# A change to a kernel

A Trainium2 kernel in raw Bass. Each change is traced through the code before it is run; then its result is given, and at the end why.

## The inputs

From the reference program:

~~~python
kernel_name = 'mk_xattn_ffn_d4_seqx_r4_5e1ba7'
~~~

The reference program's inputs, by name, type and shape:

~~~text
x: float32 [4, 1024, 256]
ctx_1024: float32 [4, 64, 256]
mask_BxSxS2_fk0: float32 [4, 1024, 64]
L0_ffn_centroids: float32 [8, 256]
L0_ffn_ln_g: float32 [256]
L0_ffn_ln_b: float32 [256]
L0_ffn_w1: float32 [8, 256, 1024]
L0_ffn_b1: float32 [8, 1024]
L0_ffn_w2: float32 [8, 1024, 256]
L0_ffn_b2: float32 [8, 256]
L1_xattn_Wq: float32 [256, 256]
L1_xattn_bq: float32 [256]
L1_xattn_Wk: float32 [256, 256]
L1_xattn_bk: float32 [256]
L1_xattn_Wv: float32 [256, 256]
L1_xattn_bv: float32 [256]
L1_xattn_Wo: float32 [256, 256]
L1_xattn_bo: float32 [256]
L1_ffn_Wr: float32 [256, 8]
L1_ffn_W1: float32 [8, 256, 1024]
L1_ffn_W2: float32 [8, 1024, 256]
L2_xattn_qkv_w: float32 [768, 256]
L2_xattn_qkv_b: float32 [768]
L2_xattn_sa_out_w: float32 [256, 256]
L2_xattn_sa_out_b: float32 [256]
L2_xattn_in_proj_w: float32 [768, 256]
L2_xattn_in_proj_b: float32 [768]
L2_xattn_mha_out_w: float32 [256, 256]
L2_xattn_mha_out_b: float32 [256]
L2_xattn_lin1_w: float32 [1024, 256]
L2_xattn_lin1_b: float32 [1024]
L2_xattn_lin2_w: float32 [256, 1024]
L2_xattn_lin2_b: float32 [256]
L2_xattn_ln1_g: float32 [256]
L2_xattn_ln1_b: float32 [256]
L2_xattn_ln2_g: float32 [256]
L2_xattn_ln2_b: float32 [256]
L2_xattn_ln3_g: float32 [256]
L2_xattn_ln3_b: float32 [256]
L2_ffn_weight: float32 [256, 256]
L2_ffn_gamma: float32 [256]
L2_ffn_beta: float32 [256]
L3_xattn_Wq: float32 [256, 256]
L3_xattn_bq: float32 [256]
L3_xattn_Wk: float32 [256, 256]
L3_xattn_bk: float32 [256]
L3_xattn_Wv: float32 [256, 256]
L3_xattn_bv: float32 [256]
L3_xattn_Wo: float32 [256, 256]
L3_xattn_bo: float32 [256]
L3_ffn_enc_W: float32 [256, 512]
L3_ffn_enc_b: float32 [512]
L3_ffn_s2c_W: float32 [512, 64]
L3_ffn_s2c_b: float32 [64]
L3_ffn_rW1: float32 [64, 64]
L3_ffn_rb1: float32 [64]
L3_ffn_rW2: float32 [64, 8]
L3_ffn_rb2: float32 [8]
L3_ffn_We1: float32 [8, 64, 256]
L3_ffn_be1: float32 [8, 256]
L3_ffn_We2: float32 [8, 256, 64]
L3_ffn_be2: float32 [8, 64]
L3_ffn_c2s_W: float32 [64, 512]
L3_ffn_c2s_b: float32 [512]
L3_ffn_dec_W: float32 [512, 256]
L3_ffn_dec_b: float32 [256]
L3_ffn_ln_g: float32 [256]
L3_ffn_ln_b: float32 [256]
~~~

## The kernel

This version passes the check below. Parts that the changes do not touch are left out, as marked.

~~~python
import numpy as np
import concourse.bass as bass
from concourse import mybir
from contextlib import ExitStack
FP32 = mybir.dt.float32
BF16 = mybir.dt.bfloat16
I32 = mybir.dt.int32
U32 = mybir.dt.uint32
ALU = mybir.AluOpType
ACT = mybir.ActivationFunctionType
AX = mybir.AxisListType.X
P = 128
B, S, D, KEYS = 4, 1024, 256, 64
T = B * S
TILES = T // P
TPB = S // P
DC = D // P
EXPERTS, F = 8, 1024
FC = F // P
LN_EPS = 1e-5
# ... lines 21 to 26 left out
def over_tiles(eng, body, lag, tiles=TILES):
    for u in range((tiles + lag + 1) // 2):
        body(u)
def wait_apart(nc, dve, sem, value, spare):
    at_least(dve, sem, value)
    if not isinstance(value, int):
        nc.vector.memset(spare, 0.0)
def at_least(eng, sem, value):
    if not (isinstance(value, int) and value <= 0):
        eng.wait_ge(sem, value)
def cols(t, w=D):
    return bass.ds(t * w, w)
def offsets(table):
    at, out = 0, {}
    for name, width in table:
        out[name] = (at, width)
        at += width
    return out, at
# ... lines 45 to 54 left out
ROWS = [(n, D) for n in ("ln_g0", "ln_b0", "bv1", "bo1", "bos2", "g1", "b1", "bv2", "bo2", "g2", "b2", "lin2_b",
# ... lines 56 to 64 left out
class Norm:
    def __init__(self, k, sb, sem, name):
        self.nc, self.neghalf, self.eps, self.spare = k.nc, k.neghalf, k.eps, k.spare
        self.st, self.mv, self.rstd = sb(name + "_st", [P, 12]), sb(name + "_mv", [P, 4]), sb(name + "_rstd", [P, 2])
        self.stats_done = sem(name + "_stats_done")
        self.rstd_done = sem(name + "_rstd_done")
        self.done = sem(name + "_done")
    def stats(self, dve, src, t, q):
        self.nc.vector.bn_stats(self.st[:, 6 * q:6 * q + 6], src).then_inc(self.stats_done, 1)
        wait_apart(self.nc, dve, self.stats_done, t * 2 + 1, self.spare)
        self.nc.vector.bn_aggr(self.mv[:, 2 * q:2 * q + 2], self.st[:, 6 * q:6 * q + 6]).then_inc(self.stats_done, 1)
    def power(self, pool, t, q):
        pool.wait_ge(self.stats_done, t * 2 + 2)
# ... lines 78 to 81 left out
        self.nc.gpsimd.tensor_tensor(self.rstd[:, q:q + 1], self.rstd[:, q:q + 1], self.neghalf,
                                     ALU.pow).then_inc(self.rstd_done, 1)
    def apply(self, dve, out, src, t, q):
        dve.wait_ge(self.rstd_done, t * 2 + 2)
        self.nc.vector.tensor_scalar(out, src, self.mv[:, 2 * q:2 * q + 1], self.rstd[:, q:q + 1],
                                     ALU.subtract, ALU.mult).then_inc(self.done, 1)
class Flip:
    def __init__(self, k, sem, name, bank):
        self.nc, self.ident, self.bank = k.nc, k.ident, bank
        self.turned, self.copied = sem(name + "_turned"), sem(name + "_copied")
    def turn(self, pe, src, t, pieces=DC):
        at_least(pe, self.copied, t)
        for c in range(pieces):
            last = self.nc.tensor.transpose(self.bank[:, c * P:(c + 1) * P], src(c), self.ident)
        last.then_inc(self.turned, 1)
    def copy(self, act, dst, t, pieces=DC):
        act.wait_ge(self.turned, t + 1)
        self.nc.scalar.activation(dst, self.bank[:, 0:pieces * P], ACT.Copy).then_inc(self.copied, 1)
def stage_tools(ctx, k, name):
    used = []
    def sb(n, shape, dtype=FP32):
        return ctx.enter_context(k.nc.sbuf_tensor(f"{name}_{n}", shape, dtype))
    def sem(n):
        used.append(k.nc.alloc_semaphore(f"{name}_{n}"))
        return used[-1]
    def clear():
        k.nc.clear_and_free_semaphores(used)
        k.nc.all_engine_barrier(sem_only=True)
    ctx.callback(clear)
    return sb, sem
# ... lines 112 to 117 stand in the diff
            if (at := lagged(u, par, lag, tiles)) is not None:
                step(*at)
GROUP = 256
GROUP0, GROUP1 = GROUP, 128
SORTED = T + (EXPERTS - 1) * GROUP1
def context_attention(k, rows, scores):
    nc, x, ps = k.nc, k.x, k.ps
    with ExitStack() as ctx:
        sb, sem = stage_tools(ctx, k, "ca")
        ln = Norm(k, sb, sem, "ln")
        h, hT = sb("h", [P, 2 * D]), sb("hT", [P, 2 * D])
# ... lines 129 to 132 left out
        flip = Flip(k, sem, "h", ps[0])
# ... lines 134 to 147 left out
        gain, shift = part_of(ROWS, k.rows, "ln_g0"), part_of(ROWS, k.rows, "ln_b0")
        centroids = k.part("centroids").rearrange("p (c e) -> p c e", c=DC)
        by_expert = scores[:, :].rearrange("p (e t) -> p e t", t=TILES)
        outer, inner = Norm(k, sb, sem, "outer"), Norm(k, sb, sem, "inner")
        n, nT = sb("n", [P, 2 * D]), sb("nT", [P, 2 * D])
        nflip = Flip(k, sem, "n", ps[1])
        rows_loaded = sem("rows_loaded")
        x_added = sem("x_added")
        affine = sem("affine")
# ... lines 157 to 160 left out
        with nc.Block() as block:
# ... lines 162 to 188 left out
            def _(pool):
# ... lines 190 to 199 left out
                def scale(t, q, _):
# ... lines 201 to 214 left out
            def _(dve):
# ... lines 216 to 219 left out
                def stats(t, q, _):
                    dve.wait_ge(tiles_loaded, t + 1)
                    ln.stats(dve, x[:, cols(t)], t, q)
                def apply(t, q, _):
                    at_least(dve, flip.turned, t - 1)
                    ln.apply(dve, h[:, q * D:(q + 1) * D], x[:, cols(t)], t, q)
# ... lines 226 to 247 left out
                def outer_stats(t, q, _):
                    wait_apart(nc, dve, x_done, t + 1, k.spare)
                    outer.stats(dve, x[:, cols(t)], t, q)
                def outer_apply(t, q, _):
                    outer.apply(dve, rows[:, cols(t)], x[:, cols(t)], t, q)
                    wait_apart(nc, dve, outer.done, t + 1, k.spare)
                    inner.stats(dve, rows[:, cols(t)], t, q)
                def inner_apply(t, q, _):
                    dve.wait_ge(x_added, t + 1)
                    at_least(dve, affine, t * 2 - 2)
                    at_least(dve, nflip.turned, t - 1)
                    at_least(dve, kept, t - 1)
                    inner.apply(dve, n[:, q * D:(q + 1) * D], rows[:, cols(t)], t, q)
# ... lines 261 to 325 left out
def flat(steps, tiles=TILES):
    for at in range(tiles + max(lag for lag, _ in steps)):
        for lag, step in steps:
            if 0 <= at - lag < tiles:
                step(at - lag, (at - lag) % 2, 0)
def head_attention(k, name, heads, table, buf, bq, bk, bv, bo, src, normalised, causal=False, loads=(), ahead=None, arrive=None):
    nc, ps, ident = k.nc, k.ps, k.ident
# ... lines 333 to 337 left out
    WIDE = heads * KEYS
    HALVES = WIDE // 512
    W = R + 2
    part = lambda n: part_of(table, buf, n).rearrange("p (c o) -> p c o", c=DC)
# ... lines 342 to 347 left out
    with ExitStack() as ctx:
        sb, sem = stage_tools(ctx, k, name)
# ... lines 350 to 355 left out
        hT, qT = sb("hT", [P, 2 * D]), sb("qT", [P, 2 * D])
# ... lines 357 to 360 left out
        ln = Norm(k, sb, sem, "ln") if normalised else None
        p_bank, hq_bank, mix_bank, o_bank = ps[G], ps[G + 1], ps[G + 2], ps[G + 3]
        flip, oflip = Flip(k, sem, "h", hq_bank), Flip(k, sem, "o", o_bank)
# ... lines 364 to 369 left out
        shifted = sem("shifted")
# ... lines 371 to 373 left out
        scaled = sem("scaled")
        projected = sem("projected")
        biased = sem("biased")
        added = sem("added")
        more_loaded = sem("more_loaded")
# ... lines 379 to 383 left out
        TURN = FIRST + (5 if ahead else 2)
        SCORE, MIX, OUT = TURN + 1, TURN + 2, TURN + 3
        KV = DC + 1 + B * DC + B + B + 1
        diagonal = ahead(k, sb, sem, src) if ahead else None
        arrival = arrive(k, sb, sem, src) if arrive else None
        with nc.Block() as block:
# ... lines 390 to 396 stand in the diff
                    arrival.load(sp)
            @block.tensor
            def _(pe):
                for m in range(DC):
                    for c in range(DC):
# ... lines 402 to 412 left out
                def turn_h(t, q, _):
                    at_least(pe, q_set, t * 2)
                    if normalised:
                        pe.wait_ge(ln.done, t + 1)
                        flip.turn(pe, lambda c: h[:, q * D + c * P:q * D + (c + 1) * P], t)
                    else:
                        pe.wait_ge(diagonal.affine, t * 2 + 2)
                        flip.turn(pe, lambda c: src[:, t * D + c * P:t * D + (c + 1) * P], t)
                def project_q(t, q, _):
                    pe.wait_ge(flip.copied, t + 1)
# ... lines 423 to 438 left out
                def turn_p(i):
                    def turn(t, q, _):
                        pe.wait_ge(exped, t + 1)
                        at_least(pe, p_copied, t * HALVES + i)
                        for j in range(4):
                            at = q * WIDE + i * 512 + j * P
                            last = nc.tensor.transpose(p_bank[:, j * P:(j + 1) * P], p[:, at:at + P], ident)
                        last.then_inc(p_turned, 1)
# ... lines 447 to 474 left out
            def _(pool):
                def power(t, q, _):
                    ln.power(pool, t, q)
# ... lines 478 to 543 left out
                def stats(t, q, _):
                    if arrival:
                        dve.wait_ge(arrival.added, t + 1)
                    ln.stats(dve, src[:, cols(t)], t, q)
                def apply(t, q, _):
                    at_least(dve, flip.turned, t - 1)
                    ln.apply(dve, h[:, q * D:(q + 1) * D], src[:, cols(t)], t, q)
# ... lines 551 to 576 left out
                    def copy(t, q, _):
                        act.wait_ge(p_turned, t * HALVES + i + 1)
                        at_least(act, mixed, t - 1)
                        at = q * WIDE + i * 512
                        nc.scalar.activation(pT[:, at:at + 512], p_bank[:, :], ACT.Copy).then_inc(p_copied, 1)
# ... lines 582 to 592 left out
def assigned_experts(k, scores):
    nc, ps, ident = k.nc, k.ps, k.ident
    NIB, ROUNDS = 15, 8
    SHARE = T // EXPERTS
    A = SHARE // P
    LO, HI = 32, 16
# ... lines 599 to 601 left out
        sb, sem = stage_tools(ctx, k, "ae")
# ... lines 603 to 609 left out
        equal, before = sb("equal", [P, TILES + 1], BF16), sb("before", [P, TILES + 1], BF16)
# ... lines 611 to 614 left out
        iota_i, iota, row_i, row = sb("iota_i", [P, LO], I32), sb("iota", [P, LO]), sb("row_i", [P, 1], I32), sb("row", [P, 1])
# ... lines 616 to 624 left out
        hid, res = sb("hid", [P, FC * SHARE]), sb("res", [P, A * D])
        b2 = sb("b2", [P, 2 * D])
# ... lines 627 to 635 left out
        turned, copied = sem("turned"), sem("copied")
        hid_made, hid_set = sem("hid_made"), sem("hid_set")
        res_made, res_copied, res_set = sem("res_made"), sem("res_copied"), sem("res_set")
# ... lines 639 to 808 left out
                def copy(e, c):
                    act.wait_ge(turned, e * DC + c + 1)
                    at_least(act, hid_made, e * FC)
                    nc.scalar.activation(rowsT[:, c * SHARE:(c + 1) * SHARE], turn_bank[:, :], ACT.Copy).then_inc(copied, 1)
# ... lines 813 to 841 left out
                def sums(e, r):
                    pe.wait_ge(counted, e * ROUNDS + r + 1)
                    nc.tensor.matmul(count_bank[:, 0:NIB], ones16[:, :], count[:, :], start=True, stop=True).then_inc(summed, 1)
# ... lines 845 to 933 left out
def place(k, rows, name, padded):
    nc, ps = k.nc, k.ps
    NG = SORTED // GROUP1
    HALF = (NG + 1) // 2
    with ExitStack() as ctx:
        sb, sem = stage_tools(ctx, k, name)
        PAD = TILES // 2
        bufs = [sb(f"scan{i}", [P, EXPERTS * (PAD + TILES)]) for i in range(2)]
        before, spread = sb("before", [P, EXPERTS * TILES]), sb("spread", [P, EXPERTS * TILES])
        totals, posf, base = sb("totals", [P, EXPERTS]), sb("posf", [P, TILES]), sb("base", [P, EXPERTS])
        size, sizei, at_or_past = sb("size", [P, EXPERTS]), sb("sizei", [P, EXPERTS], I32), sb("past", [P, 2 * HALF * 7])
        earlier = sb("earlier", [P, EXPERTS])
# ... lines 946 to 1007 left out
def expert_ffn(k, name, w1, w2, func, GROUP, tiles, sub, sets, biased):
    nc, ps, ident = k.nc, k.ps, k.ident
    A = GROUP // P
# ... lines 1011 to 1013 left out
        sb, sem = stage_tools(ctx, k, name)
        w1s, w2s = sb("w1", [P, sets * DC * F]), sb("w2", [P, sets * FC * D])
        rows, rowsT = sb("rows", [P, 2 * A * D]), sb("rowsT", [P, 2 * DC * GROUP])
        hid, res = sb("hid", [P, FC * GROUP]), sb("res", [P, 2 * A * D])
        b2 = sb("b2", [P, sets * D]) if biased else None
        b1, eb1, b1_set = sb("b1", [P, FC]), k.part("eb1"), sem("b1_set")
# ... lines 1020 to 1022 left out
        turned, copied = sem("turned"), sem("copied")
        hid_made, hid_set = sem("hid_made"), sem("hid_set")
        res_made, res_set = sem("res_made"), sem("res_set")
# ... lines 1026 to 1098 left out
                def copy(t, q, g, pair, gp, r):
                    act.wait_ge(turned, t + 1)
                    at_least(act, hid_made, (t - 1) * BLOCKS)
                    nc.scalar.activation(rowsT[:, q * DC * GROUP:(q + 1) * DC * GROUP], ps[0][:, 0:DC * GROUP],
                                         ACT.Copy).then_inc(copied, 1)
# ... lines 1104 to 1145 left out
    RING = 8
    with ExitStack() as ctx:
        sb, sem = stage_tools(ctx, k, name)
        got = sb("got", [P, RING * D])
        arrived = [sem(f"arrived{i}") for i in range(RING)]
        added = sem("added")
# ... lines 1152 to 1179 left out
def layer0(k):
    with ExitStack() as ctx:
        scores = ctx.enter_context(k.nc.sbuf_tensor("scores0", [P, EXPERTS * TILES], FP32))
        with ExitStack() as inner:
            rows = inner.enter_context(k.nc.sbuf_tensor("rows0", [P, TILES * D], FP32))
# ... lines 1185 to 1187 left out
    RING = 4
# ... lines 1189 to 1192 left out
        self.added = sem("results_added")
# ... lines 1194 to 1206 left out
    nc, x, ps = k.nc, k.x, k.ps
# ... lines 1208 to 1210 left out
        sb, sem = stage_tools(ctx, k, "r1")
        ln = Norm(k, sb, sem, "ln")
        h, hT = sb("h", [P, 2 * D]), sb("hT", [P, 2 * D])
        logits, best = sb("logits", [P, TILES * EXPERTS]), sb("best", [P, TILES * 8])
        same, seen, lead = sb("same", [P, EXPERTS * TILES]), sb("seen", [P, TILES]), sb("lead", [P, TILES])
        flip = Flip(k, sem, "h", ps[0])
# ... lines 1217 to 1221 left out
                def stats(t, q, _):
                    ln.stats(dve, x[:, cols(t)], t, q)
                def apply(t, q, _):
                    at_least(dve, flip.turned, t - 1)
                    at_least(dve, kept, t - 1)
                    ln.apply(dve, h[:, q * D:(q + 1) * D], x[:, cols(t)], t, q)
# ... lines 1228 to 1256 left out
                def copy(t, q, _):
                    at_least(act, scored, t - 1)
                    flip.copy(act, hT[:, q * D:(q + 1) * D], t)
# ... lines 1260 to 1268 left out
                def turn(t, q, _):
                    pe.wait_ge(ln.done, t + 1)
                    flip.turn(pe, lambda c: h[:, q * D + c * P:q * D + (c + 1) * P], t)
# ... lines 1272 to 1279 left out
def layer1_ffn(k):
    with ExitStack() as ctx:
        rows = ctx.enter_context(k.nc.sbuf_tensor("rows1", [P, TILES * D], FP32))
# ... lines 1283 to 1286 left out
class DiagonalAttention:
    def __init__(self, k, sb, sem, y):
        self.k, self.nc, self.y = k, k.nc, y
        part = lambda n: part_of(SEC2, k.sec2, n).rearrange("p (c o) -> p c o", c=DC)
        self.row = lambda n: part_of(ROWS, k.rows, n)
        self.vs, self.os = part("vs"), part("os")
        self.pre, self.post = Norm(k, sb, sem, "pre"), Norm(k, sb, sem, "post")
        self.h, self.hT, self.hb = sb("dh", [P, 2 * D]), sb("dhT", [P, 2 * D]), sb("dhb", [P, 2 * D])
# ... lines 1295 to 1297 left out
        self.flip = Flip(k, sem, "dh", self.turn_bank)
        self.folded, self.fold_copied, self.bias_set = sem("folded"), sem("fold_copied"), sem("bias_set")
        self.projected = sem("d_projected")
        self.biased, self.added = sem("d_biased"), sem("d_added")
        self.affine = sem("affine")
# ... lines 1303 to 1330 left out
    def stats(self, dve):
        return lambda t, q, _: self.pre.stats(dve, self.k.x[:, cols(t)], t, q)
    def pre_power(self, pool):
        return lambda t, q, _: self.pre.power(pool, t, q)
    def apply(self, dve):
        def step(t, q, _):
            at_least(dve, self.flip.turned, t - 1)
            at_least(dve, self.biased, t - 1)
            self.pre.apply(dve, self.h[:, q * D:(q + 1) * D], self.k.x[:, cols(t)], t, q)
        return step
    def bias(self, pool):
# ... lines 1342 to 1350 left out
    def turn(self, pe):
        def step(t, q, _):
            pe.wait_ge(self.pre.done, t + 1)
            self.flip.turn(pe, lambda c: self.h[:, q * D + c * P:q * D + (c + 1) * P], t)
        return step
    def copy(self, act):
        def step(t, q, _):
            at_least(act, self.projected, t - 1)
            self.flip.copy(act, self.hT[:, q * D:(q + 1) * D], t)
        return step
    def project(self, pe):
        def step(t, q, _):
            pe.wait_ge(self.flip.copied, t + 1)
# ... lines 1364 to 1367 left out
            last.then_inc(self.projected, 1)
        return step
    def add(self, dve):
        def step(t, q, _):
            dve.wait_ge(self.projected, t + 1)
            dve.wait_ge(self.biased, t + 1)
            self.nc.vector.tensor_tensor(self.y[:, cols(t)], self.out_bank, self.hb[:, q * D:(q + 1) * D],
                                         ALU.add).then_inc(self.added, 1)
            dve.wait_ge(self.added, t + 1)
            self.post.stats(dve, self.y[:, cols(t)], t, q)
        return step
    def post_power(self, pool):
        return lambda t, q, _: self.post.power(pool, t, q)
    def post_apply(self, dve):
        def step(t, q, _):
            at_least(dve, self.affine, t * 2 - 2)
            self.post.apply(dve, self.z[:, q * D:(q + 1) * D], self.y[:, cols(t)], t, q)
        return step
    def scale(self, pool):
        def step(t, q, _):
            part = self.z[:, q * D:(q + 1) * D]
            pool.wait_ge(self.post.done, t + 1)
            self.nc.gpsimd.tensor_tensor(part, part, self.row("g1"), ALU.mult).then_inc(self.affine, 1)
            pool.wait_ge(self.affine, t * 2 + 1)
            self.nc.gpsimd.tensor_tensor(self.y[:, cols(t)], part, self.row("b1"), ALU.add).then_inc(self.affine, 1)
        return step
def feed_forward(k, y, peak):
    nc, x, ps = k.nc, k.x, k.ps
    row = lambda n: part_of(ROWS, k.rows, n)
# ... lines 1397 to 1532 stand in the diff
    absw, keep, sign = sb("absw", [P, DC * D]), sb("keep", [P, DC * D]), sb("sign", [P, DC * D])
    sums, delta = sb("sums", [P, 2]), sb("delta", [P, 1])
    chain, asked, given = sem("chain"), sem("asked"), sem("given")
    def vector(dve):
        done = [0]
        def step(ins):
            done[0] += 1
            ins.then_inc(chain, 1)
            dve.wait_ge(chain, done[0])
        step(nc.vector.tensor_scalar(absw[:, :], w, -1.0, None, ALU.mult))
        step(nc.vector.tensor_tensor(absw[:, :], absw[:, :], w, ALU.max))
        nc.vector.tensor_reduce(sums[:, 0:1], absw[:, :], AX, ALU.add).then_inc(asked, 1)
        dve.wait_ge(given, 1)
        step(nc.vector.tensor_scalar(delta[:, :], ps[0][:, 0:1], 1.0 / (D * D), 0.7, ALU.mult, ALU.mult))
        step(nc.vector.tensor_scalar(keep[:, :], absw[:, :], delta[:, :], None, ALU.is_gt))
        step(nc.vector.tensor_tensor(absw[:, :], absw[:, :], keep[:, :], ALU.mult))
        step(nc.vector.tensor_reduce(sums[:, 0:1], absw[:, :], AX, ALU.add))
        nc.vector.tensor_reduce(sums[:, 1:2], keep[:, :], AX, ALU.add).then_inc(asked, 1)
        step(nc.vector.tensor_scalar(sign[:, :], w, 0.0, None, ALU.is_gt))
        step(nc.vector.tensor_scalar(absw[:, :], w, 0.0, None, ALU.is_lt))
        step(nc.vector.tensor_tensor(sign[:, :], sign[:, :], absw[:, :], ALU.subtract))
# ... lines 1554 to 1558 left out
    def tensor(pe):
        pe.wait_ge(asked, 1)
        nc.tensor.matmul(ps[0][:, 0:1], k.ones[:, :], sums[:, 0:1], start=True, stop=True).then_inc(given, 1)
        pe.wait_ge(asked, 2)
        nc.tensor.matmul(ps[0][:, 0:2], k.ones[:, :], sums[:, :], start=True, stop=True).then_inc(given, 1)
    return vector, tensor
def quantised_product(k, n_all, peak):
    nc, x, ps = k.nc, k.x, k.ps
    MAGIC = 1.5 * 2 ** 23
    QMAX = 127.0
    with ExitStack() as ctx:
        sb, sem = stage_tools(ctx, k, "qp")
        top, topT, scale = sb("top", [P, P]), sb("topT", [P, 1]), sb("scale", [P, 1])
# ... lines 1572 to 1574 left out
        with nc.Block() as block:
            @block.vector
            def _(dve):
                done = [0]
# ... lines 1579 to 1596 left out
        turned, copied, made, added = sem("turned"), sem("copied"), sem("made"), sem("added")
        turned_bank = ps[0][:, 0:P].bitcast(BF16)
        with nc.Block() as block:
            @block.vector
            def _(dve):
                def quantise(t, q, _):
                    part = n[:, q * D:(q + 1) * D]
                    at_least(dve, rounded, t * 3 - 3)
                    nc.vector.tensor_scalar(part, n_all[:, cols(t)], inv[:, :], MAGIC, ALU.mult, ALU.add).then_inc(rounded, 1)
# ... lines 1606 to 1610 left out
                def add(t, q, _):
                    dve.wait_ge(made, t + 1)
                    nc.vector.scalar_tensor_tensor(x[:, cols(t)], ps[1 + q][:, 0:D], out_scale[:, :], x[:, cols(t)],
                                                   ALU.mult, ALU.add).then_inc(added, 1)
                over_tiles(dve, lambda u: run_lagged(u, [(2, add), (0, quantise)]), 2)
            @block.scalar
            def _(act):
                def copy(t, q, _):
                    act.wait_ge(turned, t + 1)
                    at_least(act, made, t - 1)
                    nc.scalar.activation(wholeT[:, q * D:(q + 1) * D], turned_bank, ACT.Copy).then_inc(copied, 1)
                over_tiles(act, lambda u: run_lagged(u, [(0, copy)]), 0)
            @block.tensor
            def _(pe):
                def turn(t, q, _):
                    pe.wait_ge(rounded, t * 3 + 3)
                    at_least(pe, copied, t)
                    for c in range(DC):
                        last = nc.tensor.transpose(turned_bank[:, c * P:(c + 1) * P],
                                                   whole[:, q * D + c * P:q * D + (c + 1) * P], k.ident16[:, :])
                    last.then_inc(turned, 1)
                def product(t, q, _):
                    pe.wait_ge(copied, t + 1)
                    at_least(pe, added, t - 1)
                    for c in range(DC):
                        last = nc.tensor.matmul(ps[1 + q][:, 0:D], wholeT[:, q * D + c * P:q * D + (c + 1) * P],
                                                k.tern[:, c * D:(c + 1) * D], start=(c == 0), stop=(c == DC - 1))
                    last.then_inc(made, 1)
                over_tiles(pe, lambda u: run_lagged(u, [(0, turn), (0, product)]), 0)
def layer2(k):
# ... lines 1641 to 1647 stand in the diff
def gated_experts(k):
    nc, x, ps, ident = k.nc, k.x, k.ps, k.ident
    part3 = lambda n, c: part_of(SEC3, k.secA, n).rearrange("p (c o) -> p c o", c=c)
    part65 = lambda n: part_of(SEC65, k.sec65, n)
    row = lambda n: part_of(ROWS, k.rows, n)
# ... lines 1653 to 1655 left out
    at65, _ = offsets(SEC65)
    M, H, HC, E = 64, 512, 4, EXPERTS
    N, WIDE = 4, 4 * P
    STEPS = TILES // N
    PAIRS = E // 2
    with ExitStack() as ctx:
        sb, sem = stage_tools(ctx, k, "ge")
        st, mv, rstd = sb("st", [P, 6 * N]), sb("mv", [P, 2 * N]), sb("rstd", [P, N])
        post_st, post_mv, post_rstd = sb("post_st", [P, 6 * N]), sb("post_mv", [P, 2 * N]), sb("post_rstd", [P, N])
        h, hT = sb("h", [P, N * D]), sb("hT", [P, DC * WIDE])
        encT, contT, routeT = sb("encT", [P, HC * WIDE]), sb("contT", [P, WIDE]), sb("routeT", [M + 1, WIDE])
# ... lines 1667 to 1669 left out
        hid = k.sec2[:, 0:8 * WIDE]
# ... lines 1671 to 1681 left out
        turned, copied = sem("turned"), sem("copied")
# ... lines 1683 to 1686 left out
        gating, ranking, z_set, z_sig, gate_set = [sem(n) for n in ("gating", "ranking", "z_set", "z_sig", "gate_set")]
        gate_turned, gate_copied, gate_stored, gate_spread = [sem(n) for n in ("gate_turned", "gate_copied", "gate_stored",
                                                                             "gate_spread")]
        hid_made, even_set, odd_set = sem("hid_made"), sem("even_set"), sem("odd_set")
# ... lines 1691 to 1693 left out
        post_stats, post_rstd_set, post_applied = sem("post_stats"), sem("post_rstd_set"), sem("post_applied")
# ... lines 1695 to 1705 left out
        with nc.Block() as block:
# ... lines 1707 to 1734 left out
            def _(pe):
# ... lines 1736 to 1749 left out
                def turn(s, c):
# ... lines 1751 to 1855 left out
                def copy(s, c):
                    act.wait_ge(turned, s * DC + c + 1)
                    at_least(act, enc_made, s * HC)
                    nc.scalar.activation(hT[:, c * WIDE:(c + 1) * WIDE], side[:, :], ACT.Copy).then_inc(copied, 1)
# ... lines 1860 to 1934 left out
                def stats(s):
                    for i in range(N):
                        nc.vector.bn_stats(st[:, 6 * i:6 * i + 6], x[:, cols(tile(s, i))]).then_inc(pre_stats, 1)
                    at_least(dve, pre_rstd, s * 2)
                    for i in range(N):
                        dve.wait_ge(pre_stats, s * 2 * N + i + 1)
                        nc.vector.bn_aggr(mv[:, 2 * i:2 * i + 2], st[:, 6 * i:6 * i + 6]).then_inc(pre_stats, 1)
                def apply(s):
                    dve.wait_ge(pre_rstd, s * 2 + 2)
                    dve.wait_ge(pre_stats, (s + 1) * 2 * N)
                    at_least(dve, turned, s * DC)
                    for i in range(N):
                        nc.vector.tensor_scalar(h[:, i * D:(i + 1) * D], x[:, cols(tile(s, i))], mv[:, 2 * i:2 * i + 1],
                                                rstd[:, i:i + 1], ALU.subtract, ALU.mult).then_inc(applied, 1)
# ... lines 1949 to 2042 left out
            def _(pool):
                def power(s):
                    pool.wait_ge(pre_stats, (s + 1) * 2 * N)
                    at_least(pool, applied, s * N)
                    nc.gpsimd.tensor_tensor(rstd[:, :], mv[:, :].rearrange("p (i v) -> p i v", v=2)[:, :, 1],
                                            k.eps.to_broadcast([P, N]), ALU.add).then_inc(pre_rstd, 1)
                    pool.wait_ge(pre_rstd, s * 2 + 1)
                    nc.gpsimd.tensor_tensor(rstd[:, :], rstd[:, :], k.neghalf.to_broadcast([P, N]), ALU.pow).then_inc(pre_rstd, 1)
# ... lines 2051 to 2058 left out
                def finish(s):
                    for i in range(N):
# ... lines 2061 to 2065 left out
                        nc.gpsimd.tensor_tensor(part, part, row("ln_b3"), ALU.add).then_inc(finished, 1)
# ... lines 2067 to 2088 left out
def stages(k):
    layer0(k)
    head_attention(k, "h1", 16, SEC1, k.secA, "bq1", "bk1", "bv1", "bo1", k.x, True, causal=True, arrive=ArrivingResults)
# ... lines 2092 to 2094 left out
def build(nc, args, out):
    k = Kit()
    k.nc = nc
    (k.d_x, k.d_mask, k.d_sec0, k.d_sec1, k.d_sec2, k.d_sec3, k.d_sec65, k.d_rows,
# ... lines 2099 to 2103 left out
    with ExitStack() as ctx:
        sb = lambda n, s, d=FP32: ctx.enter_context(nc.sbuf_tensor(n, s, d))
        k.x = sb("x", [P, TILES * D])
        k.sec0 = sb("sec0", [P, offsets(SEC0)[1]])
        k.secA = sb("secA", [P, offsets(SEC3)[1]])
        k.sec2 = sb("sec2", [P, offsets(SEC2)[1]])
        k.sec65 = sb("sec65", [65, offsets(SEC65)[1]])
        k.rows = sb("rows", [P, offsets(ROWS)[1]])
# ... lines 2112 to 2117 stand in the diff
        k.gate1 = sb("gate1", [P, TILES])
        k.tern, k.alpha = sb("tern", [P, DC * D], BF16), sb("alpha", [P, 1])
        k.packs = [(SEC0, k.sec0)]
        k.ident = k.part("ident")
        k.psum = ctx.enter_context(nc.psum_tensor("banks", [P, 8 * 512], FP32))
        k.ps = [k.psum[:, i * 512:(i + 1) * 512] for i in range(8)]
# ... lines 2124 to 2126 left out
def kernel(**inputs):
# ... lines 2128 to 2144 left out
    sec0 = dict(
        ident=np.eye(P, dtype=f32), tri=(p[:, None] < p[None, :]).astype(f32),
# ... lines 2147 to 2163 left out
    sec2 = dict(vs=kmajor(qkv_w[2 * D:].T), os=kmajor(i["L2_xattn_sa_out_w"].T), wq=kmajor(inw[:D].T),
                wk=kmajor(inw[D:2 * D].T), wv=kmajor(inw[2 * D:].T), wo=kmajor(i["L2_xattn_mha_out_w"].T),
                lin1=kmajor(i["L2_xattn_lin1_w"].T), lin2=kmajor(i["L2_xattn_lin2_w"].T),
# ... lines 2167 to 2175 left out
    rows = dict(ln_g0=i["L0_ffn_ln_g"], ln_b0=i["L0_ffn_ln_b"], bv1=i["L1_xattn_bv"], bo1=i["L1_xattn_bo"],
                bos2=i["L2_xattn_sa_out_b"], g1=i["L2_xattn_ln1_g"], b1=i["L2_xattn_ln1_b"], bv2=inb[2 * D:],
                bo2=i["L2_xattn_mha_out_b"], g2=i["L2_xattn_ln2_g"], b2=i["L2_xattn_ln2_b"],
                lin2_b=i["L2_xattn_lin2_b"], g3=i["L2_xattn_ln3_g"], b3=i["L2_xattn_ln3_b"],
                gamma=i["L2_ffn_gamma"], beta=i["L2_ffn_beta"], bv3=i["L3_xattn_bv"], bo3=i["L3_xattn_bo"],
# ... lines 2181 to 2194 left out
~~~

## The check

Each version is built for the chip and then run in the instruction-level simulator with its race detector on. The run must end, and the outputs must be finite and agree with the reference within bounds. A version can fail by a data race, a semaphore race, a deadlock, NaN or inf, wrong values, a read of memory that it has not written, or a refusal by the build. The simulator fills memory that was never written with NaN and refuses most reads of bytes that still belong to an earlier tile.

## Change 1, to the kernel above

~~~diff
--- before.py
+++ after.py
@@ -112,6 +112,9 @@
 def part_of(table, buf, name):
     at, _ = offsets(table)
     return buf[:, at[name][0]:at[name][0] + at[name][1]]
+def columns_of(k, name):
+    at = offsets(ROWS)[0][name][0]
+    return k.d_rows[at:at + 2 * D].rearrange("(j p) -> p j", p=P)
 def run_lagged(u, steps, tiles=TILES):
     for par in range(2):
         for lag, step in steps:
@@ -390,7 +393,8 @@
             @block.sync
             def _(sp):
                 for to, of in loads:
-                    sp.dma_start(to, of).then_inc(more_loaded, 16)
+                    with nc.allow_non_contiguous_dma(reason="vectors of 256, one number a partition"):
+                        sp.dma_start(to, of).then_inc(more_loaded, 16)
                 if loads:
                     sp.wait_ge(more_loaded, 16 * len(loads))
                 if arrival:
@@ -1397,136 +1401,204 @@
     lin1 = part_of(SEC2, k.sec2, "lin1").rearrange("p (c f) -> p c f", c=DC)
     lin2 = part_of(SEC2, k.sec2, "lin2").rearrange("p (f d) -> p f d", f=FC)
     b1 = k.part("lin1_b")
-    HALF = FC // 2
+    N, RING = 4, 4
+    STEPS = TILES // N
+    WIDE = N * P
+    AHEAD = 6
     with ExitStack() as ctx:
         sb, sem = stage_tools(ctx, k, "ff")
-        pre, post = Norm(k, sb, sem, "pre"), Norm(k, sb, sem, "post")
-        h, hT, hid = sb("h", [P, 2 * D]), sb("hT", [P, 2 * D]), sb("hid", [P, 2 * F])
-        z = sb("z", [P, 2 * D])
-        flip = Flip(k, sem, "h", ps[0])
-        affine = sem("affine")
-        biased = sem("biased")
-        hid_made = sem("hid_made")
-        act_set, dve_set = sem("act_set"), sem("dve_set")
-        projected, added = sem("projected"), sem("added")
-        affine3 = sem("affine3")
-        x_added = sem("x_added")
-        outer, inner, n = Norm(k, sb, sem, "outer"), Norm(k, sb, sem, "inner"), sb("n", [P, 2 * D])
-        affine_n = sem("affine_n")
-        peaked = sem("peaked")
+        hT = k.sec2[:, 0:2 * DC * WIDE]
+        z = k.sec2[:, 2 * DC * WIDE:2 * DC * WIDE + RING * D]
+        hid = sb("hid", [P, FC * WIDE])
+        w, v = sb("w", [P, 2 * D]), sb("v", [P, 2 * D])
+        after = sb("after", [P, D])
+        st, mv = sb("st", [P, 12]), sb("mv", [P, 2 * RING])
+        post_st, post_mv = sb("post_st", [P, 12]), sb("post_mv", [P, 2 * RING])
+        sum_st, sum_mv = sb("sum_st", [P, 12]), sb("sum_mv", [P, 2 * RING])
+        rstd, offset = sb("rstd", [P, RING]), sb("offset", [P, RING])
+        post_rstd, sum_rstd = sb("post_rstd", [P, RING]), sb("sum_rstd", [P, RING])
+        after_set = sem("after_set")
+        stats_done, factors, factor_set = sem("stats_done"), sem("factors"), sem("factor_set")
+        z_set, scaled = sem("z_set"), sem("scaled")
+        turned, copied = sem("turned"), sem("copied")
+        hid_made, hid_set, hid_used = sem("hid_made"), sem("hid_set"), sem("hid_used")
+        res_made, added = sem("res_made"), sem("added")
+        post_stats, post_factors, post_set = sem("post_stats"), sem("post_factors"), sem("post_set")
+        shifted, gained, x_set = sem("shifted"), sem("gained"), sem("x_set")
+        sum_stats, sum_factors, sum_set = sem("sum_stats"), sem("sum_factors"), sem("sum_set")
+        gained_n, n_set, peaked = sem("gained_n"), sem("n_set"), sem("peaked")
+        gain2, shift2 = k.affine2[:, 0:DC], k.affine2[:, DC:2 * DC]
+        one = lambda a, t: a[:, t % RING:t % RING + 1]
+        mean = lambda a, t: a[:, t % RING * 2:t % RING * 2 + 1]
+        var = lambda a, t: a[:, t % RING * 2 + 1:t % RING * 2 + 2]
+        both = lambda a, t: a[:, t % RING * 2:t % RING * 2 + 2]
+        of_ring = lambda a, t: a[:, t % RING * D:(t % RING + 1) * D]
+        def result_bank(s, a):
+            return ps[4 + a][:, 0:D] if s == STEPS - 1 else ps[4 + 2 * (s % 2) + a // 2][:, a % 2 * D:(a % 2 + 1) * D]
         with nc.Block() as block:
             @block.vector
             def _(dve):
+                nc.vector.tensor_tensor(after[:, :], row("b2"), row("lin2_b"), ALU.add).then_inc(after_set, 1)
                 def stats(t, q, _):
-                    pre.stats(dve, y[:, cols(t)], t, q)
-                def apply(t, q, _):
-                    at_least(dve, flip.turned, t - 1)
-                    at_least(dve, biased, t - 1)
-                    pre.apply(dve, h[:, q * D:(q + 1) * D], y[:, cols(t)], t, q)
-                def hidden(t, q, _):
-                    dve.wait_ge(hid_made, t * 2 + 2)
-                    at_least(dve, projected, t - 1)
-                    for j in range(HALF):
-                        f = HALF + j
-                        last = nc.vector.tensor_scalar(hid[:, q * F + f * P:q * F + (f + 1) * P], ps[2][:, j * P:(j + 1) * P],
-                                                       b1[:, f:f + 1], 0.0, ALU.add, ALU.max)
-                    last.then_inc(dve_set, 1)
+                    nc.vector.bn_stats(st[:, 6 * q:6 * q + 6], y[:, cols(t)]).then_inc(stats_done, 1)
+                    dve.wait_ge(stats_done, t * 2 + 1)
+                    at_least(dve, factor_set, t - RING + 1)
+                    nc.vector.bn_aggr(both(mv, t), st[:, 6 * q:6 * q + 6]).then_inc(stats_done, 1)
                 def add(t, q, _):
-                    dve.wait_ge(projected, t + 1)
-                    dve.wait_ge(biased, t + 1)
-                    nc.vector.tensor_tensor(y[:, cols(t)], ps[3 + q][:, 0:D], y[:, cols(t)], ALU.add).then_inc(added, 1)
-                    wait_apart(nc, dve, added, t + 1, k.spare)
-                    post.stats(dve, y[:, cols(t)], t, q)
-                def apply_post(t, q, _):
-                    at_least(dve, x_added, t - 1)
-                    post.apply(dve, z[:, q * D:(q + 1) * D], y[:, cols(t)], t, q)
-                def bias(t, q, _):
-                    dve.wait_ge(affine, t * 2 + 2)
-                    nc.vector.tensor_tensor(y[:, cols(t)], h[:, q * D:(q + 1) * D], row("lin2_b"), ALU.add)\
-                        .then_inc(biased, 1)
-                def add_x(t, q, _):
-                    dve.wait_ge(affine3, t * 2 + 2)
-                    nc.vector.tensor_tensor(x[:, cols(t)], z[:, q * D:(q + 1) * D], x[:, cols(t)], ALU.add)\
-                        .then_inc(x_added, 1)
-                def outer_stats(t, q, _):
-                    wait_apart(nc, dve, x_added, t + 1, k.spare)
-                    outer.stats(dve, x[:, cols(t)], t, q)
-                def outer_apply(t, q, _):
-                    outer.apply(dve, y[:, cols(t)], x[:, cols(t)], t, q)
-                    wait_apart(nc, dve, outer.done, t + 1, k.spare)
-                    inner.stats(dve, y[:, cols(t)], t, q)
-                def inner_apply(t, q, _):
-                    at_least(dve, affine_n, t * 2 - 2)
-                    inner.apply(dve, n[:, q * D:(q + 1) * D], y[:, cols(t)], t, q)
-                def peak_of(t, q, _):
-                    dve.wait_ge(affine_n, t * 2 + 2)
-                    nc.vector.tensor_reduce(peak[:, bass.ds(t, 1)], y[:, cols(t)], AX, ALU.max,
+                    dve.wait_ge(res_made, t + 1)
+                    dve.wait_ge(scaled, t * 2 + 2)
+                    nc.vector.tensor_tensor(y[:, cols(t)], result_bank(t // N, t % N), y[:, cols(t)], ALU.add).then_inc(added, 1)
+                    dve.wait_ge(added, t + 1)
+                    nc.vector.bn_stats(post_st[:, 6 * q:6 * q + 6], y[:, cols(t)]).then_inc(post_stats, 1)
+                    dve.wait_ge(post_stats, t * 2 + 1)
+                    nc.vector.bn_aggr(both(post_mv, t), post_st[:, 6 * q:6 * q + 6]).then_inc(post_stats, 1)
+                def add_norm(t, q, _):
+                    part = w[:, q * D:(q + 1) * D]
+                    dve.wait_ge(post_stats, t * 2 + 2)
+                    at_least(dve, x_set, t - 1)
+                    nc.vector.scalar_tensor_tensor(part, y[:, cols(t)], mean(post_mv, t), row("g3"), ALU.subtract,
+                                                   ALU.mult).then_inc(gained, 1)
+                    dve.wait_ge(gained, t + 1)
+                    dve.wait_ge(post_set, t + 1)
+                    dve.wait_ge(shifted, t + 1)
+                    nc.vector.scalar_tensor_tensor(x[:, cols(t)], part, one(post_rstd, t), x[:, cols(t)], ALU.mult,
+                                                   ALU.add).then_inc(x_set, 1)
+                    dve.wait_ge(x_set, t + 1)
+                    nc.vector.bn_stats(sum_st[:, 6 * q:6 * q + 6], x[:, cols(t)]).then_inc(sum_stats, 1)
+                    dve.wait_ge(sum_stats, t * 2 + 1)
+                    nc.vector.bn_aggr(both(sum_mv, t), sum_st[:, 6 * q:6 * q + 6]).then_inc(sum_stats, 1)
+                def norm_of_norm(t, q, _):
+                    part = v[:, q * D:(q + 1) * D]
+                    dve.wait_ge(sum_stats, t * 2 + 2)
+                    at_least(dve, n_set, t - 1)
+                    nc.vector.scalar_tensor_tensor(part, x[:, cols(t)], mean(sum_mv, t), row("gamma"), ALU.subtract,
+                                                   ALU.mult).then_inc(gained_n, 1)
+                    dve.wait_ge(gained_n, t + 1)
+                    dve.wait_ge(sum_set, t + 1)
+                    nc.vector.scalar_tensor_tensor(y[:, cols(t)], part, one(sum_rstd, t), row("beta"), ALU.mult,
+                                                   ALU.add).then_inc(n_set, 1)
+                    dve.wait_ge(n_set, t + 1)
+                    nc.vector.tensor_reduce(peak[:, t:t + 1], y[:, cols(t)], AX, ALU.max,
                                             apply_absolute_value=True).then_inc(peaked, 1)
-                over_tiles(dve, lambda u: run_lagged(u, [(1, apply), (0, stats), (5, apply_post), (9, inner_apply),
-                                                         (2, hidden), (2, bias), (7, outer_apply), (6, add_x),
-                                                         (6, outer_stats), (10, peak_of), (3, add)]), 10)
+                flat([(AHEAD + 5, add_norm), (AHEAD + 4, add), (0, stats), (AHEAD + 6, norm_of_norm)])
             @block.gpsimd
             def _(pool):
+                def find_factor(t, q, _):
+                    to = one(rstd, t)
+                    pool.wait_ge(stats_done, t * 2 + 2)
+                    at_least(pool, z_set, t - RING + 1)
+                    nc.gpsimd.tensor_tensor(to, var(mv, t), k.eps, ALU.add).then_inc(factors, 1)
+                    pool.wait_ge(factors, t * 2 + 1)
+                    nc.gpsimd.tensor_tensor(to, to, k.neghalf, ALU.pow).then_inc(factors, 1)
+                    pool.wait_ge(factors, t * 2 + 2)
+                    nc.gpsimd.tensor_scalar(one(offset, t), to, mean(mv, t), -1.0, ALU.mult, ALU.mult).then_inc(factor_set, 1)
                 def scale(t, q, _):
-                    part = h[:, q * D:(q + 1) * D]
-                    pool.wait_ge(pre.done, t + 1)
-                    nc.gpsimd.tensor_tensor(part, part, row("g2"), ALU.mult).then_inc(affine, 1)
-                    pool.wait_ge(affine, t * 2 + 1)
-                    nc.gpsimd.tensor_tensor(part, part, row("b2"), ALU.add).then_inc(affine, 1)
-                def finish(t, q, _):
-                    part = z[:, q * D:(q + 1) * D]
-                    pool.wait_ge(post.done, t + 1)
-                    nc.gpsimd.tensor_tensor(part, part, row("g3"), ALU.mult).then_inc(affine3, 1)
-                    pool.wait_ge(affine3, t * 2 + 1)
-                    nc.gpsimd.tensor_tensor(part, part, row("b3"), ALU.add).then_inc(affine3, 1)
-                def affine_of(t, q, _):
-                    part = n[:, q * D:(q + 1) * D]
-                    pool.wait_ge(inner.done, t + 1)
-                    nc.gpsimd.tensor_tensor(part, part, row("gamma"), ALU.mult).then_inc(affine_n, 1)
-                    pool.wait_ge(affine_n, t * 2 + 1)
-                    nc.gpsimd.tensor_tensor(y[:, cols(t)], part, row("beta"), ALU.add).then_inc(affine_n, 1)
-                over_tiles(pool, lambda u: run_lagged(u, [(1, scale), (0, lambda t, q, _: pre.power(pool, t, q)),
-                                                          (5, finish), (4, lambda t, q, _: post.power(pool, t, q)),
-                                                          (8, lambda t, q, _: inner.power(pool, t, q)), (9, affine_of),
-                                                          (6, lambda t, q, _: outer.power(pool, t, q))]), 9)
+                    if t == 0:
+                        pool.wait_ge(after_set, 1)
+                    pool.wait_ge(z_set, t + 1)
+                    nc.gpsimd.tensor_tensor(y[:, cols(t)], of_ring(z, t), row("g2"), ALU.mult).then_inc(scaled, 1)
+                    pool.wait_ge(scaled, t * 2 + 1)
+                    nc.gpsimd.tensor_tensor(y[:, cols(t)], y[:, cols(t)], after[:, :], ALU.add).then_inc(scaled, 1)
+                def shift(t, q, _):
+                    nc.gpsimd.tensor_tensor(x[:, cols(t)], x[:, cols(t)], row("b3"), ALU.add).then_inc(shifted, 1)
+                def find_post_factor(t, q, _):
+                    to = one(post_rstd, t)
+                    pool.wait_ge(post_stats, t * 2 + 2)
+                    at_least(pool, x_set, t - RING + 1)
+                    nc.gpsimd.tensor_tensor(to, var(post_mv, t), k.eps, ALU.add).then_inc(post_factors, 1)
+                    pool.wait_ge(post_factors, t + 1)
+                    nc.gpsimd.tensor_tensor(to, to, k.neghalf, ALU.pow).then_inc(post_set, 1)
+                def find_sum_factor(t, q, _):
+                    to = one(sum_rstd, t)
+                    pool.wait_ge(sum_stats, t * 2 + 2)
+                    at_least(pool, n_set, t - RING + 1)
+                    nc.gpsimd.tensor_scalar(to, var(sum_mv, t), 1.0 + LN_EPS, LN_EPS ** 2, ALU.mult, ALU.add).then_inc(sum_factors, 1)
+                    pool.wait_ge(sum_factors, t + 1)
+                    nc.gpsimd.tensor_tensor(to, to, k.neghalf, ALU.pow).then_inc(sum_set, 1)
+                flat([(AHEAD + 4, find_post_factor), (0, find_factor), (AHEAD + 5, find_sum_factor), (1, scale), (AHEAD, shift)])
             @block.scalar
             def _(act):
-                def copy(t, q, _):
-                    at_least(act, hid_made, t * 2 - 2)
-                    flip.copy(act, hT[:, q * D:(q + 1) * D], t)
-                def hidden(t, q, _):
-                    act.wait_ge(hid_made, t * 2 + 1)
-                    at_least(act, projected, t - 1)
-                    for f in range(HALF):
-                        last = nc.scalar.activation(hid[:, q * F + f * P:q * F + (f + 1) * P], ps[1][:, f * P:(f + 1) * P],
-                                                    ACT.Relu, bias=b1[:, f:f + 1])
-                    last.then_inc(act_set, 1)
-                over_tiles(act, lambda u: run_lagged(u, [(1, copy), (2, hidden)]), 2)
+                def normalise(t):
+                    act.wait_ge(factor_set, t + 1)
+                    at_least(act, turned, t - RING + 1)
+                    at_least(act, scaled, (t - RING + 1) * 2)
+                    nc.scalar.activation(of_ring(z, t), y[:, cols(t)], ACT.Identity, scale=one(rstd, t),
+                                         bias=one(offset, t)).then_inc(z_set, 1)
+                def copy(t):
+                    s, a = t // N, t % N
+                    act.wait_ge(turned, t + 1)
+                    at_least(act, hid_made, (s - 1) * FC)
+                    for c in range(DC):
+                        at = (s % 2 * DC + c) * WIDE + a * P
+                        nc.scalar.activation(hT[:, at:at + P], ps[0][:, c * P:(c + 1) * P], ACT.Identity, scale=gain2[:, c:c + 1],
+                                             bias=shift2[:, c:c + 1]).then_inc(copied, 1)
+                def hidden(s, f):
+                    act.wait_ge(hid_made, s * FC + f + 1)
+                    if f < FC - 1:
+                        at_least(act, hid_used, (s - 1) * (FC - 1) + f + 1)
+                    else:
+                        at_least(act, res_made, s * N)
+                    nc.scalar.activation(hid[:, f * WIDE:(f + 1) * WIDE], ps[1 + f % 3][:, :], ACT.Relu,
+                                         bias=b1[:, f:f + 1]).then_inc(hid_set, 1)
+                for at in range(1 - AHEAD, TILES):
+                    s, i = at // N, at % N
+                    if at >= 0:
+                        hidden(s, 2 * i)
+                    if 0 <= at + AHEAD - 1 < TILES:
+                        normalise(at + AHEAD - 1)
+                    if at >= 0:
+                        hidden(s, 2 * i + 1)
+                    if 0 <= at + AHEAD - 2 < TILES:
+                        copy(at + AHEAD - 2)
             @block.tensor
             def _(pe):
-                def turn(t, q, _):
-                    pe.wait_ge(affine, t * 2 + 2)
-                    flip.turn(pe, lambda c: h[:, q * D + c * P:q * D + (c + 1) * P], t)
-                def hidden(t, q, _):
-                    pe.wait_ge(flip.copied, t + 1)
-                    for half, read in ((0, act_set), (1, dve_set)):
-                        at_least(pe, read, t)
-                        for j in range(HALF):
-                            f = half * HALF + j
-                            for c in range(DC):
-                                last = nc.tensor.matmul(ps[1 + half][:, j * P:(j + 1) * P], lin1[:, c, f * P:(f + 1) * P],
-                                                        hT[:, q * D + c * P:q * D + (c + 1) * P],
-                                                        start=(c == 0), stop=(c == DC - 1))
-                        last.then_inc(hid_made, 1)
-                def project(t, q, _):
-                    at_least(pe, added, t - 1)
+                def turn(t):
+                    pe.wait_ge(z_set, t + 1)
+                    at_least(pe, copied, t * DC)
+                    for c in range(DC):
+                        last = nc.tensor.transpose(ps[0][:, c * P:(c + 1) * P], of_ring(z, t)[:, c * P:(c + 1) * P], k.ident)
+                    last.then_inc(turned, 1)
+                def hidden(s, f):
+                    if f == 0:
+                        pe.wait_ge(copied, (s + 1) * N * DC)
+                    at_least(pe, hid_set, s * FC + f - 2 if f > 2 else s * FC)
+                    for c in range(DC):
+                        at = (s % 2 * DC + c) * WIDE
+                        last = nc.tensor.matmul(ps[1 + f % 3][:, :], lin1[:, c, f * P:(f + 1) * P], hT[:, at:at + WIDE],
+                                                start=(c == 0), stop=(c == DC - 1))
+                    last.then_inc(hid_made, 1)
+                def sums(s, f):
+                    pe.wait_ge(hid_set, s * FC + f + 1)
+                    if f == 0:
+                        at_least(pe, added, (s - 1) * N)
+                    for a in range(N):
+                        last = nc.tensor.matmul(result_bank(s, a), hid[:, f * WIDE + a * P:f * WIDE + (a + 1) * P], lin2[:, f, :],
+                                                start=(f == 0 and a % 2 == 0), stop=(f == FC - 1), skip_group_check=True)
+                        if f == FC - 1:
+                            last.then_inc(res_made, 1)
+                    if f < FC - 1:
+                        last.then_inc(hid_used, 1)
+                for t in range(N):
+                    turn(t)
+                for s in range(STEPS - 1):
+                    hidden(s, 0)
+                    hidden(s, 1)
                     for f in range(FC):
-                        if f % HALF == 0:
-                            pe.wait_ge((act_set, dve_set)[f // HALF], t + 1)
-                        last = nc.tensor.matmul(ps[3 + q][:, 0:D], hid[:, q * F + f * P:q * F + (f + 1) * P], lin2[:, f, :],
+                        sums(s, f)
+                        if f + 2 < FC:
+                            hidden(s, f + 2)
+                        if f % 2 == 0:
+                            turn((s + 1) * N + f // 2)
+                s = STEPS - 1
+                for f in range(FC):
+                    hidden(s, f)
+                pe.wait_ge(hid_set, STEPS * FC)
+                pe.wait_ge(added, s * N)
+                for a in range(N):
+                    for f in range(FC):
+                        last = nc.tensor.matmul(result_bank(s, a), hid[:, f * WIDE + a * P:f * WIDE + (a + 1) * P], lin2[:, f, :],
                                                 start=(f == 0), stop=(f == FC - 1))
-                    last.then_inc(projected, 1)
-                over_tiles(pe, lambda u: run_lagged(u, [(2, hidden), (1, turn), (3, project)]), 3)
+                    last.then_inc(res_made, 1)
 def ternary_weights(k, sb, sem):
     nc, ps = k.nc, k.ps
     w = part_of(SEC2, k.sec2, "tern")
@@ -1641,7 +1713,7 @@
     with ExitStack() as ctx:
         y = ctx.enter_context(k.nc.sbuf_tensor("y2", [P, TILES * D], FP32))
         head_attention(k, "h2", 8, SEC2, k.sec2, "bq2", "bk2", "bv2", "bo2", y, False,
-                       ahead=DiagonalAttention, loads=[(k.secA[:, :], k.d_sec3)])
+                       ahead=DiagonalAttention, loads=[(k.secA[:, :], k.d_sec3), (k.affine2[:, :], columns_of(k, "g2"))])
         peak = ctx.enter_context(k.nc.sbuf_tensor("peak", [P, TILES], FP32))
         feed_forward(k, y, peak)
         quantised_product(k, y, peak)
@@ -2112,6 +2184,7 @@
         k.neghalf, k.eps, k.spare = [sb(n, [P, 1])[:, 0:1] for n in ("neghalf", "eps", "spare")]
         k.ones = sb("ones", [P, P])
         k.ident16 = sb("ident16", [P, P], BF16)
+        k.affine2 = sb("affine2", [P, 2 * DC])
         k.pos = sb("pos", [P, TILES], I32)
         k.tile_expert = sb("tile_expert", [P, 40], I32)
         k.onehot = sb("onehot", [P, EXPERTS * TILES])
~~~

### Trace

1. The hunks in order.
   - `columns_of` reads `k.d_rows[at:at + 2 * D]` as `[P, 4]`.
   - The sync block wraps its loads in `allow_non_contiguous_dma`; semaphore `more_loaded`.
   - `feed_forward` is rewritten. It has N=4, STEPS=8 and WIDE=512. `hT` and `z` sit in `k.sec2` columns 0:3072, and there are new SBUF scratch buffers. It uses PSUM bank 0 (turns), banks 1-3 (hidden) and banks 4-7 (results), with about 25 semaphores.
   - `layer2` passes a second load into `k.affine2`.
   - `build` adds `affine2`, `[P, 4]`.

2. Load of `affine2`. Does `g2` have `b2` next to it? `ROWS` prints `"g2", "b2"` in sequence, so j=0,1 is the gain and j=2,3 the shift. `gain2` and `shift2` slice exactly that. Two DMAs add 32, and `sp.wait_ge(more_loaded, 16 * len(loads))` waits for 32, so neither can be counted alone. The rank of `d_rows` is in left-out lines. The bytes are written in the attention block, before `feed_forward`.

3. `sec2` reuse. `hT` takes 2·2·512 = 2048 columns and `z` takes 4·256 = 1024, ending at 3072. The host dict lists vs, os, wq, wk, wv, wo before lin1. Six matrices of 2·256 columns make 3072, so lin1 would start there. The `SEC2` table itself is left out. The attention that read these is an earlier block.

4. Stats and normalise. For t=0, `bn_stats` makes `stats_done` 1 and `bn_aggr` makes it 2. Pool waits for 2, makes `factors` 1 and 2, then `factor_set` 1. ACT waits for `factor_set` t+1. For t=4, `mv` slot 0 is rewritten after `factor_set` >= 1, `rstd` after `z_set` >= 1, and `z` after `turned` >= 1 and `scaled` >= 2. Each names tile 0 finished. Pool overwrites `y` only after `z_set`, which follows both reads of that tile. This ring closes.

5. Turn and copy. `turn(t)` waits `copied` >= 2t, and `copy` makes two increments a tile, so bank 0 alternates cleanly. `copy` of step s waits `hid_made` >= (s-1)·8, so the half of `hT` used by step s-2 is done.

6. Hidden banks. f=3 reuses bank 1 after `hid_set` >= 8s+1, which is f=0 read. f=0..2 wait for 8s, the whole earlier step. `hid` rewrite: for s=1, f=0 it needs `hid_used` >= 1; for s=7, f=6 it needs 49 = 7·7, all that exist. f=7 waits `res_made` >= 4s. Counts agree.

7. Could the queues lock? PE at step s, f=2j needs `normalise(4s+4+j)`, which ACT issues at at=4s+j-1, behind hidden pieces PE has already issued. DVE runs `add(4s)` at trip 4s+10. That needs step s finished, hence factors through tile 4s+8, which Pool made at trip 4s+8. Pool trip 4s+9 needs `add(4s-1)`, of step s-1. The final PE wait is `added` >= 28. Tile 27 is added at DVE trip 37, and its chain needs only step 6 results and `post_set` of tile 26. No cycle is found.

8. Vector tail. `w` waits `x_set` >= t-1 and `v` waits `n_set` >= t-1, two-deep. `post_mv` at t is rewritten after `add_norm(t-1)` on the same queue waited `post_set` >= t, so Pool's read of slot t-4 is over. `sum_mv` likewise follows `norm_of_norm(t-2)`. `x` is shifted by Pool before `dve.wait_ge(shifted, t + 1)`.

9. Values. The combined factor is var·(1+e)+e². (v+e)·(v/(v+e)+e) = v+ev+e², equal. `y` becomes z·g2 + b2 + lin2_b + product, as before.

10. Accumulation flags. For steps 0..6, tiles a=0,1 share a bank, and `start=(f == 0 and a % 2 == 0)` clears once. a=1 then finds clear bits and overwrites, the first idiom the Trainium skill's PSUM page gives for groups in disjoint columns. Values close.

11. Who reads these shared banks, and when? In `sums`, at f=7, `last.then_inc(res_made, 1)` follows each a, not the pair. For s=0, a=0 writes `ps[4][:, 0:256]` and makes `res_made` 1; the next PE instruction, a=1, writes `ps[4][:, 256:512]` on all partitions. DVE's `add(0)` waits `dve.wait_ge(res_made, t + 1)`, that is 1, and `scaled` >= 2, then reads `ps[4][:, 0:256]`. Does another wait cover a=1? Its remaining waits concern `scaled` and earlier same-queue work; none names `res_made` 2. PE's a=1 waits on nothing from DVE. So the write and the read are unordered in one bank and all four quadrants. The columns are disjoint, but the skill's PSUM page states that TensorE writes and VectorE reads collide per bank and quadrant, disjoint columns included. The same holds for a=0,1 in every step through s=6.

12. The last step. `result_bank` gives `ps[4 + a]`, one bank a tile, after `added` >= 28. There, reading tile a while writing a+1 touches different banks, so the conflict of step 11 is absent.

13. Operands. Pool touches SBUF only, each vector add has one PSUM input, and `affine2` adds 16 bytes a partition. New stage scratch is roughly 5 KiB larger; the total cannot be formed from the printed lines.

14. Weighing. Rings, counts and algebra hold. The one open place is the per-tile `res_made` over a shared bank in steps 0..6, unordered between PE and DVE. It is a conflict by bank, though not by byte; a detector that compares only bytes would let it by. The forecast is a PSUM bank conflict, with moderate confidence.

Verdict before the run: it fails with a data race (chance of passing: 46 in 100).

### Result

The version failed with a data race.

~~~text
PsumBankConflict: PSUM bank conflict (core 0): DVE READ(banks) and the earlier PE WRITE(banks) both use PSUM bank 4, partitions 0-31, and nothing orders them: the earlier instruction is PE instruction #4273 and engine DVE is only synchronized with PE instructions through #4272.
Prior Instruction I-19327 :  PE Matmult out=[dt.float32@banks_set+2304:[[4096, 128], [1, 256]]] in=[dt.float32@sec2_set+6912:[[7680, 128], [1, 256]], dt.float32@ff_hid_set+3712:[[4096, 128], [1, 128]]] start_tensor_calc=False stop_tensor_calc=True tile_size=(128, 128) tile_position=(0, 0)  update:S[ff_res_made]++1
Current Instruction I-17200 : DVE TensorTensor wait:S[ff_scaled]>=2 out=[dt.float32@y2_set:[[8192, 128], [1, 256]]] in=[dt.float32@banks_set+2048:[[4096, 128], [1, 256]], dt.float32@y2_set:[[8192, 128], [1, 256]]] op=AluOpType.add  update:S[ff_added]++1
~~~

## Trying a fix

Step 11 found it: PE #4273 is the f=7, a=1 matmul at 2304 in bank 4; DVE's read at 2048 follows only #4272, a=0. `add` must wait for both tiles of the pair, t // 2 * 2 + 2, which keeps the packed banks.

~~~diff
--- before.py
+++ after.py
@@ -1446,5 +1446,5 @@
                     nc.vector.bn_aggr(both(mv, t), st[:, 6 * q:6 * q + 6]).then_inc(stats_done, 1)
                 def add(t, q, _):
-                    dve.wait_ge(res_made, t + 1)
+                    dve.wait_ge(res_made, t // 2 * 2 + 2)
                     dve.wait_ge(scaled, t * 2 + 2)
                     nc.vector.tensor_tensor(y[:, cols(t)], result_bank(t // N, t % N), y[:, cols(t)], ALU.add).then_inc(added, 1)
~~~

Tiles 0 and 1 now wait for 2, tiles 2 and 3 for 4, so each read follows every write of its bank. PE needs nothing from DVE between the two matmuls of a pair, hence no new cycle, and the largest wait, 32, is the number made. Reuse two steps later already waits on `added`. No space is added. The remaining risk is a second fault that this one hid, in the vector tail or in left-out lines. Chance of passing: 87 in 100.

The patched version passed the check.

The run confirms that the wait for both tiles of a pair removes the conflict; the patched version was not run on a chip. In steps 0 to 6 it adds just the missing order. In step 7 it over-orders: tiles 28 and 30 wait for 29 and 31 in other banks, an overlap given up. "Reuse two steps later" omits step 7, which retakes step 6's banks after `added` >= 28.

## Why change 1 failed

The deciding rule is the Trainium skill's PSUM page: two engines in one bank and quadrant must be ordered, even at disjoint columns.

Before the change neighbouring tiles took different banks, `ps[3 + q]`, and PE's wait on `added` held back the next tile of the same bank, so a tile's own `projected` count covered every matmul that could be in that bank during its `add`.

The fault would also show on a chip if the two overlapped: the page measures `PSUM_COLLISION`, status 1004 and wrong data read. Not run on a chip.

The trace in hindsight. The forecast was right, and step 11 decided it. Step 12 holds as well: in the last step the own count would have been enough, though the patched version rounds up there too.

Step 7, "needs only step 6 results and `post_set` of tile 26", is false: DVE trip 37 also waits `shifted` >= 27 and `scaled` >= 56. Its "That needs step s finished" is false as well of the failing version: there `add(4s)` waits for `res_made` >= 4s+1, the first of the step's four. Step 13, "each vector add has one PSUM input", is false of the add into `after`, which has none.

Steps 2, 3 and 13 rested partly on left-out lines. The message's lin2 operand, sec2+6912 = 5120+7·256, fits step 3's layout. Step 14's doubt is settled: the detector compares banks.

To carry over. When a change packs two result tiles into one PSUM bank but still signals each tile's matmul separately, check that each read by another engine is ordered against every matmul that writes the same bank and quadrant, not only its own tile's: the read waits for the last of them, or the later ones wait for the read.
